# A change to a kernel

A Trainium2 kernel in raw Bass. Each change is traced through the code before it is run; then its result is given, and at the end why.

## The inputs

From the reference program:

~~~python
kernel_name = 'mk_seq_preln_d2_jaxref_r8_1499e8'
~~~

The reference program's inputs, by name, type and shape:

~~~text
L0_attn_hidden_states: float32 [4, 1024, 128]
L0_attn_wq: float32 [128, 128]
L0_attn_bq: float32 [128]
L0_attn_wk: float32 [128, 128]
L0_attn_bk: float32 [128]
L0_attn_wv: float32 [128, 128]
L0_attn_bv: float32 [128]
L0_attn_wo: float32 [128, 128]
L0_attn_bo: float32 [128]
L0_attn_wfq: float32 [128, 128]
L0_attn_bfq: float32 [128]
L0_attn_wfg: float32 [128, 128]
L0_attn_bfg: float32 [128]
L0_attn_up: float32 [16, 1, 8]
L0_attn_uz: float32 [16, 1, 8]
L0_ffn_gate_w: float32 [64, 128]
L0_ffn_gate_b: float32 [64]
L0_ffn_w1: float32 [64, 88, 128]
L0_ffn_w2: float32 [64, 128, 88]
L0_ffn_w3: float32 [64, 88, 128]
L0_ffn_ws1: float32 [176, 128]
L0_ffn_ws2: float32 [128, 176]
L0_ffn_ws3: float32 [176, 128]
L1_attn_ln1_g: float32 [128]
L1_attn_ln1_b: float32 [128]
L1_attn_wq: float32 [128, 128]
L1_attn_wk: float32 [128, 128]
L1_attn_wv: float32 [128, 128]
L1_attn_wo: float32 [128, 128]
L1_attn_bo: float32 [128]
L1_attn_ln2_g: float32 [128]
L1_attn_ln2_b: float32 [128]
L1_attn_w_ff1: float32 [128, 512]
L1_attn_b_ff1: float32 [512]
L1_attn_w_ff2: float32 [512, 128]
L1_attn_b_ff2: float32 [128]
L1_attn_w_d: float32 [128, 128]
L1_attn_b_d: float32 [128]
L1_ffn_router_w: float32 [8, 128]
L1_ffn_gate_w: float32 [8, 128, 256]
L1_ffn_gate_b: float32 [8, 256]
L1_ffn_up_w: float32 [8, 128, 256]
L1_ffn_up_b: float32 [8, 256]
L1_ffn_down_w: float32 [8, 256, 128]
L1_ffn_down_b: float32 [8, 128]
~~~

## The kernel

This version passes the check below. Parts that the changes do not touch are left out, as marked.

~~~python
from contextlib import ExitStack, contextmanager
import concourse.bass as bass
from concourse import mybir
F32 = mybir.dt.float32
F32R = mybir.dt.float32r
BF16 = mybir.dt.bfloat16
I32 = mybir.dt.int32
U32 = mybir.dt.uint32
ALU = mybir.AluOpType
ACT = mybir.ActivationFunctionType
X_AXIS = mybir.AxisListType.X
P = 128
D = 128
B, S = 4, 1024
NT = B * S // P
TB = S // P
# ... lines 17 to 23 left out
LS = 2
# ... lines 25 to 45 left out
def project_batches(nc, t, sem, ps):
    ctx = ExitStack()
    with ctx:
# ... lines 49 to 66 left out
        X, tp, qraw, kraw, vtok, cohi, colo = (t[n] for n in ("X", "tp", "qraw", "kraw", "vtok", "cohi", "colo"))
# ... lines 68 to 82 left out
        def _(sp):
            def rows(b):
                sp.dma_start(X[:, b * TB:(b + 1) * TB, :],
# ... lines 86 to 129 left out
        def _(dve):
            def statistics(b):
                dve.wait_ge(rows_in[b], 16)
                s = Steps(dve, st_own, b * STAT_STEPS, alone=True)
                for i in range(b * TB, (b + 1) * TB):
                    s.done(dve.bn_stats(stats[:, i, :], X[:, i, :]))
# ... lines 136 to 142 left out
            def normalise(b):
# ... lines 144 to 146 left out
                for i in range(TB):
                    n = b * TB + i
                    last = dve.tensor_scalar(xn[:, b % 2, i, :], X[:, n, :], mv[:, n, 0:1], rstd[:, n:n + 1],
# ... lines 150 to 373 left out
    def __init__(self, events, after=None, b=None):
        self.events, self.after = sorted(events, key=lambda x: x[0]), after
# ... lines 376 to 398 left out
def attend(nc, t, sem, ps):
    ctx = ExitStack()
    with ctx:
# ... lines 402 to 428 left out
        def maxima(w, steps):
            lo = HS * (w - 1) - LEAD
            out = []
            for j in range(GH * HT * 2):
                k, r = divmod(j, 4)
                if k in steps:
                    out.append((lo + k + (0.1, 0.2, 0.6, 0.7)[r], "X", w,
# ... lines 436 to 464 left out
        for r in (first_ring, batch0, ring_of(1, False, False)):
            assert all(x[1] == "X" for x in r.events[-Ring.BANKS:])
# ... lines 467 to 523 left out
        def _(e):
            def event(b, ring, n):
# ... lines 526 to 538 left out
                elif kind == "X":
# ... lines 540 to 619 left out
        def _(dve):
# ... lines 621 to 631 left out
            def event(b, ring, n):
# ... lines 633 to 647 left out
                elif kind == "X":
# ... lines 649 to 662 left out
CH = 4
# ... lines 664 to 667 left out
N_TOK = B * S
# ... lines 669 to 707 left out
def project_and_gate(nc, t, sem, ps):
    ctx = ExitStack()
    with ctx:
# ... lines 711 to 727 left out
        X, att, mr, keys = t["X"], t["att"], t["mr"], t["keys"]
# ... lines 729 to 753 left out
        def _(pool):
            pool.wait_ge(loaded, LOADED)
            def bias(c):
                xc = X[:, of_chunk(c), :]
                pool.tensor_tensor(xc, xc, bo[:].unsqueeze(1).broadcast_to([P, CH, D]), ALU.add)\
# ... lines 759 to 905 left out
        def _(dve):
            Steps(dve, own).do(dve.memset(zero[:], 0.0))
            def add_projection(c):
                dve.wait_ge(proj, c + 1)
                dve.wait_ge(biased, c + 1)
                xc = X[:, of_chunk(c), :]
                dve.tensor_tensor(xc, xc, ps[6][:].rearrange("p (k d) -> p k d", k=CH),
                                  ALU.add).then_inc(added, 1)
            def statistics(c):
# ... lines 915 to 917 left out
                for i in tiles:
                    s.done(dve.bn_stats(stats[:, i, :], X[:, i, :]))
# ... lines 920 to 926 left out
            def normalise(c):
# ... lines 928 to 930 left out
                for k in range(CH):
                    i = c * CH + k
                    last = dve.tensor_scalar(xrow[:, c % XR, k, 0:D], X[:, i, :], mr[:, i, 0:1], mr[:, i, 1:2],
# ... lines 934 to 975 left out
            def finish(c):
                dve.wait_ge(down, c + 1)
                xc = X[:, of_chunk(c), :]
                dve.tensor_tensor(xc, xc, ps[6][:].rearrange("p (k d) -> p k d", k=CH),
# ... lines 980 to 1120 left out
def picked_rows(t, sb, sem):
    t["yk"] = [sb(f"yk{i}", [P, CH, K0 * D]) for i in range(EARLY_ROWS)]
    t["yk_in"] = [sem(f"p7_rows_loaded_{i}") for i in range(PICKED)]
def load_picked(sp, t, c):
    y = t["ybuf"].rearrange("(c k p s) d -> c p k (s d)", k=CH, p=P, s=K0)
    sp.dma_start(t["yk"][c % PICKED][:], y[c]).then_inc(t["yk_in"][c % PICKED], 16)
# ... lines 1127 to 1335 left out
def combine_and_attend(nc, t, sem, ps):
    ctx = ExitStack()
    with ctx:
# ... lines 1339 to 1346 left out
        t["yk"] += [sb(f"yk{i}", [P, CH, K0 * D]) for i in range(EARLY_ROWS, YB)]
        yk, ld = t["yk"], t["yk_in"]
# ... lines 1349 to 1362 left out
        X, XO, mr = t["X"], t["XO"], t["mr"]
# ... lines 1364 to 1388 left out
        def _(pool):
            def add_pairs(c):
                pool.wait_ge(ld[c % YB], 16 * (c // YB + 1))
                y = yk[c % YB]
# ... lines 1393 to 1398 left out
            for i in range(NC + 4):
                if there(i - 1):
                    c = i - 1
                    pool.wait_ge(xo_r, (c + 1) * CH)
                    xc = XO[:, tiles(c), :]
                    pool.tensor_tensor(xc, xc, bo[:].unsqueeze(1).broadcast_to([P, CH, D]), ALU.add)\
# ... lines 1405 to 1429 left out
        def _(e):
            e.wait_ge(ld8, LOADED)
            def sum_rows(c):
# ... lines 1433 to 1438 left out
                for s in range(n):
                    last = e.matmul(ps[0][:], t["ident"][:], yk[c % YB][:, :, s * D:(s + 1) * D],
# ... lines 1441 to 1516 left out
        def _(a):
            a.wait_ge(ld8, LOADED)
            def normalise(c, part):
                for k in part:
                    tile = c * CH + k
                    a.activation(XO[:, tile, :], X[:, tile, :], ACT.Identity,
                                 bias=shift[:, tile:tile + 1], scale=rv[:, 0, tile:tile + 1]).then_inc(xo_r, 1)
            def normalise_twice(c):
                a.wait_ge(rst, c + 1)
                for k in range(CH):
                    tile = c * CH + k
                    last = a.activation(h[:, c % 2, k, :], X[:, tile, :], ACT.Identity,
# ... lines 1529 to 1579 left out
        def _(dve):
            dve.wait_ge(ld8, LOADED)
            def add_rows(c):
                dve.wait_ge(summed, c + 1)
                xc = X[:, tiles(c), :]
                dve.tensor_tensor(xc, xc, ps[0][:].rearrange("p (k d) -> p k d", k=CH),
                                  ALU.add).then_inc(xs, 1)
                dve.wait_ge(xs, c + 1)
                for k in range(CH):
                    dve.bn_stats(stats[:, c * CH + k, :], X[:, c * CH + k, :]).then_inc(stat, 1)
# ... lines 1590 to 1634 left out
            def add(b):
                dve.wait_ge(projected, b + 1)
                dve.wait_ge(biased, (b + 1) * CB)
                for c in range(CB):
                    xc = XO[:, b * TB + c * CH:b * TB + (c + 1) * CH, :]
                    dve.tensor_tensor(xc, xc, ps[6 + c][:].rearrange("p (k d) -> p k d", k=CH),
# ... lines 1641 to 1691 left out
def feed_and_experts(nc, t, sem, ps):
    ctx = ExitStack()
    with ctx:
# ... lines 1695 to 1699 left out
        CPS, LIST = NC // LS, N_TOK // LS
# ... lines 1701 to 1704 left out
        rw, before, ones, slot0, tok2, tilenum, fills, biases, ld10 = (t["w10"][n] for n in (
            "rw", "before", "ones", "slot0", "tok2", "tilenum", "fills", "biases", "loaded"))
        LOADED10 = 16 * len(t["w10"]["transfers"])
        w_high, w_low, w_down = (t["w7"][n] for n in ("high", "low", "down"))
        X, XO, mr = t["X"], t["XO"], t["mr"]
# ... lines 1710 to 1720 left out
        inchunk = sb("inchunk7", [P, E1])
        place = sb("place7", [P, NT, 8])
        slot = sb("slot7", [P, NT, 2], I32)
        count, tiles, upto = sb("count7", [P, E1]), sb("tiles7", [P, E1]), sb("upto7", [P, E1])
        nil = sb("nil7", [P, E1])
        above, past = sb("above7", [P, E1, NT // LS]), sb("past7", [P, TPS, E1])
        whose, base, begin = sb("whose7", [P, TPS]), sb("base7", [P, LS, TPS]), sb("begin7", [P, TPS])
        whose_i, begin_i = sb("whose7i", [P, LS, TPS], I32), sb("begin7i", [P, LS, TPS], I32)
        b_high, b_low = (sb(n, [P, BROW * E1 // P], F32R) for n in ("bias_high", "bias_low"))
        brow = sb("brow", [P, BROW * E1], F32R)
        one2 = sb("one2", [P, P], F32R)
        mx, ex, den, pw = sb("mx7", [P, NT]), sb("ex7", [P, NT, E1]), sb("den7", [P, NT]), sb("pw7", [P, 2, NT])
        xg = sb("xg7", [P, XB, SLOT])
        xh, xl = sb("xh7", [P, 2, P], F32R), sb("xl7", [P, 2, P], F32R)
        sil, hid, hidT = (sb(n, [P, 2, F1]) for n in ("sil7", "hid7", "hidT7"))
        yo, dest = sb("yo7", [P, YB, D]), sb("dest7", [P, 2 * YB], I32)
        nrm, turned, hts, f1, gl, xoturned, xots, d1, xs, stat, own, rst, xb_r = (
            sem("p9_" + n) for n in (
                "normed", "turned", "turned_copied", "ff1_done", "gelu_done", "xo_turned", "xo_copied",
                "product_done", "x_added", "stats", "dve_steps", "rstd_ready", "x_biased"))
        rep_r, cbm, cb_r, begun, w2turned, w2ts, wfdm, wfd_r = (sem("p9_" + n) for n in (
            "bf2_spread", "bias_product", "bias_ready", "begun", "w2_turned", "w2_copied", "w2d_product",
            "w2d_ready"))
        rown, rturned, rts, lgm, ranked, pown, kown = (sem("p10_" + n) for n in (
            "row_normed", "row_turned", "row_copied", "logits", "ranked", "pick_steps", "key_steps"))
        scat = [sem(f"p10_rows_out_{i}") for i in range(RB)]
        counted, town, exd, wown, bsplit, brow_in, one_r = (sem("p10_" + n) for n in (
            "counted", "table_steps", "exp_done", "weight_steps", "bias_split", "bias_rows_in",
            "ones_ready"))
        xld = [sem(f"p11_tile_in_{i}") for i in range(XB)]
        yout = [sem(f"p11_tile_out_{i}") for i in range(YB)]
        xturned, xhs, xls, up, sl, hd, hturned, hTs, dn, yo_r, dest_r = (sem("p11_" + n) for n in (
            "turned", "high", "low", "up_done", "silu_done", "hidden_ready", "hidden_turned", "hidden_copied",
            "down_done", "y_ready", "dest_ready"))
        yld = [sem(f"p12_pairs_in_{i}") for i in range(4)]
        first_r, both_r, st = (sem("p12_" + n) for n in ("first_added", "both_added", "stored"))
        late_r, scaled = sem("p12_late_added"), sem("p12_late_scaled")
        assert LS == 2 and CPS == 4
        block = ctx.enter_context(nc.Block())
        PICK_STEPS, KEY_STEPS, TABLE_STEPS, MEAN_STEPS = 4 + 2 * CH, 6 + CH, 14, CH + 1
        pairs = t["ypair"].rearrange("(c k p s) d -> c p k (s d)", k=CH, p=P, s=2)
        out = t["out"].rearrange("b (n k p) d -> (b n) p k d", k=CH, p=P)
        yk = XO[:].rearrange("p (b k) d -> p b (k d)", b=4).rearrange("p b (k d) -> p b k d", k=CH)
        OUT_ROWS = 16 * 2 * CH
        ALL_TILES = LS * TPS
        used = lambda n, of, i: (n - i + of - 1) // of
        row_bank = lambda c: ps[6] if c <= FIRST_LATE else ps[1]
        rank_bank = lambda c: ps[2] if c < FIRST_LATE else ps[1]
        @block.sync
        def _(sp):
            for s in t["spent7"]:
                sp.sem_clear(s)
            sp.wait_ge(bsplit, 2)
            sp.wait_ge(one_r, 4)
            for i, part in enumerate((b_high, b_low)):
                sp.dma_start(f32(brow[i:i + 1, :]).rearrange("a (p n) -> a p n", p=P), f32(part[:]))\
                    .then_inc(brow_in, 16)
            def load_tile(s, j):
                n = s * TPS + j
                at = sp.value_load(begin_i[0:1, s, j:j + 1], min_val=0, max_val=SLOT_ROWS - P)
                if n >= XB:
                    sp.wait_ge(xturned, n - XB + 1)
                    sp.wait_ge(dest_r, n - XB + 1)
                sp.dma_start(xg[:, n % XB, :], t["slots"][bass.ds(at, P), :]).then_inc(xld[n % XB], 16)
            def result_in(c):
                if c % CPS == 0:
                    for i in range(YB):
                        sp.wait_ge(yout[i], 16 * used((c // CPS + 1) * TPS, YB, i))
                sp.dma_start(yk[:, c % 4, :, :], pairs[c]).then_inc(yld[c % 4], 16)
            for s in range(LS):
                for i in range(RB):
                    sp.wait_ge(scat[i], OUT_ROWS * ((s + 1) * CPS // RB))
                sp.wait_ge(town, (s + 1) * TABLE_STEPS)
                for j in range(TPS):
                    if s and j >= TPS - 20 and (j - TPS + 20) % 5 == 0:
                        result_in((s - 1) * CPS + (j - TPS + 20) // 5)
                    load_tile(s, j)
            for c in range(CPS):
                sp.wait_ge(both_r, (c + 1) * CH)
                sp.dma_start(out[c], X[:, c * CH:(c + 1) * CH, :]).then_inc(st, 16)
# ... lines 1801 to 1807 stand in the diff
        def _(pool):
            pool.memset(f32(one2[:]), 0.0).then_inc(one_r, 1)
            pool.memset(f32(brow[:]), 0.0).then_inc(one_r, 1)
            pool.memset(total[:], 0.0).then_inc(one_r, 1)
            pool.wait_ge(one_r, 3)
            pool.memset(f32(one2[0:2, :]), 1.0).then_inc(one_r, 1)
            pool.wait_ge(cb_r, 1)
            for c in range(NC):
                cs = slice(c * CH, (c + 1) * CH)
                pool.tensor_tensor(X[:, cs, :], X[:, cs, :], cb[:].unsqueeze(1).broadcast_to([P, CH, D]),
                                   ALU.add).then_inc(xb_r, 1)
            def rstd(c):
                v = mr[:, c * CH:(c + 1) * CH, 1]
                pool.wait_ge(own, (c + 1) * MEAN_STEPS)
                pool.tensor_tensor(v, v, t["neg_half"][:, 0:CH], ALU.pow).then_inc(rst, 1)
            def send(c, k, a):
                if (k, a) == (0, 0):
                    pool.wait_ge(kown, (c + 1) * KEY_STEPS)
                    stand_alone(pool)
                pool.indirect_dma_start(
                    out=t["slots"],
                    out_offset=bass.IndirectOffsetOnAxis(ap=slot[:, c * CH + k, a:a + 1], axis=0),
                    in_=rows[:, c % RB, k, :], in_offset=None).then_inc(scat[c % RB], 16)
            def result_out(n):
                pool.wait_ge(yo_r, n + 1)
                pool.wait_ge(dest_r, n + 1)
                stand_alone(pool)
                pool.indirect_dma_start(
                    out=t["ypair"],
                    out_offset=bass.IndirectOffsetOnAxis(ap=dest[:, n % (2 * YB):n % (2 * YB) + 1], axis=0),
                    in_=yo[:, n % YB, :], in_offset=None, bounds_check=2 * N_TOK - 1,
                    oob_is_err=False).then_inc(yout[n % YB], 16)
            for c in range(NC + 2):
                if 0 <= c - 2 < NC:
                    rstd(c - 2)
                if 0 <= c - 4 < FIRST_LATE:
                    for k in range(CH):
                        for a in range(2):
                            send(c - 4, k, a)
            for n in range(ALL_TILES):
                c, at = FIRST_LATE + n // (2 * CH), n % (2 * CH)
                if c < NC:
                    send(c, at // 2, at % 2)
                result_out(n)
            for i in range(YB):
                pool.wait_ge(yout[i], 16 * used(ALL_TILES, YB, i))
        @block.tensor
        def _(e):
            e.wait_ge(ld, LOADED)
            def turn(c):
                e.wait_ge(nrm, c + 1)
                if c:
                    e.wait_ge(hts, c)
                for k in range(CH):
                    last = e.transpose(ps[0][:, k * P:(k + 1) * P], h[:, c % 2, k, :], t["ident"][:])
                last.then_inc(turned, 1)
            def turn_sources(c):
                if c >= 4:
                    e.wait_ge(rts, c - 3)
                if c:
                    e.wait_ge(xots, c)
                for k in range(CH):
                    last = e.transpose(ps[6][:, k * P:(k + 1) * P], XO[:, c * CH + k, :], t["ident"][:])
                last.then_inc(xoturned, 1)
            def hidden(c):
                e.wait_ge(hts, c + 1)
                for n in range(NF):
                    if c:
                        e.wait_ge(gl, (c - 1) * NF + n + 1)
                    if n == 0 and c >= 4:
                        e.wait_ge(pown, (c - 4) * PICK_STEPS + 1)
                    if n == 1 and c >= 5:
                        e.wait_ge(kown, (c - 5) * KEY_STEPS + 1)
                    e.matmul(ps[1 + n][:], wf1[:, n * P:(n + 1) * P], hT[:, c % 2, :], start=True,
                             stop=True).then_inc(f1, 1)
            def turn_rows(c):
                e.wait_ge(rown, c + 1)
                if c <= FIRST_LATE:
                    e.wait_ge(xots, min(c + 4, NC))
                elif c == FIRST_LATE + 1:
# ... lines 1888 to 1907 left out
            def ranks(c, at):
# ... lines 1909 to 1921 left out
                e.matmul(r.rearrange("p (k e) -> p k e", e=E1), ones[:],
                         total[:, c // CPS:c // CPS + 1, :].broadcast_to([P, CH, E1]), start=False, stop=True)\
# ... lines 1924 to 1948 left out
            def count_tokens(l, at):
                e.wait_ge(kown, ((l + 1) * CPS - 1) * KEY_STEPS + 2)
# ... lines 1951 to 2031 left out
                    if n + 1 < ALL_TILES:
                        expert_of(n + 1)
                if 0 <= n - 1 < ALL_TILES:
                    turn_hidden(n - 1)
                if 0 <= n - 2 < ALL_TILES:
                    down(n - 2)
                if n + 2 < ALL_TILES:
                    turn_tile(n + 2)
                if n == 0:
                    ranks(5, NC)
                elif n == 1:
                    turn_rows(6)
                elif n == 2:
                    logits(6, NC)
                elif n == 3:
                    turn_rows(7)
                elif n == 4:
                    ranks(6, NC)
                elif n == 5:
                    logits(7, NC)
                elif n == 7:
                    ranks(7, NC)
                elif n == 9:
                    count_tokens(1, ps[1])
        @block.scalar
        def _(a):
            a.wait_ge(ld, LOADED)
            def turned_rows(c):
                a.wait_ge(turned, c + 1)
                if c >= 2:
                    a.wait_ge(f1, (c - 1) * NF)
                a.activation(hT[:, c % 2, :], ps[0][:], ACT.Identity, bias=lncol[:, 1:2],
                             scale=lncol[:, 0:1]).then_inc(hts, 1)
            def turned_sources(c):
                a.wait_ge(xoturned, c + 1)
                if c >= 2:
                    a.wait_ge(d1, c - 1)
                a.activation(xoT[:, c % 2, :], ps[6][:], ACT.Copy).then_inc(xots, 1)
            def hidden(c):
                if c >= 2:
                    a.wait_ge(d1, c - 1)
                for n in range(NF):
                    a.wait_ge(f1, c * NF + n + 1)
                    a.activation(f[:, c % 2, n, :], ps[1 + n][:], ACT.Gelu_apprx_tanh,
                                 bias=bf1[:, n:n + 1]).then_inc(gl, 1)
            def router_rows(c):
                a.wait_ge(rturned, c + 1)
                if c:
                    a.wait_ge(lgm, c)
                a.activation(xfT[:], row_bank(c)[:], ACT.Copy).then_inc(rts, 1)
            turned_rows(0)
            turned_sources(0)
            a.wait_ge(w2turned, 1)
            a.activation(wf2T[:], ps[5][:], ACT.Copy).then_inc(w2ts, 1)
            for c in range(NC + 1):
                if 0 <= c - 3 < NC:
                    router_rows(c - 3)
                if c < NC:
                    hidden(c)
                if c == 0:
                    a.wait_ge(wfdm, 1)
                    a.activation(wfd[:], ps[5][:], ACT.Copy).then_inc(wfd_r, 1)
                if c + 1 < NC:
                    turned_rows(c + 1)
                    turned_sources(c + 1)
            def high(n):
                a.wait_ge(xturned, n + 1)
                if n >= 2:
                    a.wait_ge(up, n - 1)
                a.activation(xh[:, n % 2, :], ps[0][:, 0:P], ACT.Copy, bias=1.0).then_inc(xhs, 1)
            def silu(n):
                a.wait_ge(up, n + 1)
                if n >= 2:
                    a.wait_ge(hd, n - 1)
                a.activation(sil[:, n % 2, :], ps[2 + n % 2][:, 0:F1], ACT.Silu).then_inc(sl, 1)
            def hidden_rows(n):
                a.wait_ge(hturned, n + 1)
                if n >= 2:
                    a.wait_ge(dn, n - 1)
                a.activation(hidT[:, n % 2, :], ps[4 + n % 2][:, 0:F1], ACT.Copy).then_inc(hTs, 1)
# ... lines 2112 to 2118 stand in the diff
            for n in range(2):
                high(n)
            for n in range(ALL_TILES + 1):
                if n < ALL_TILES:
                    silu(n)
                if n:
                    hidden_rows(n - 1)
                if n + 2 < ALL_TILES:
                    high(n + 2)
                if n == 1:
                    router_rows(6)
                elif n == 3:
                    router_rows(7)
                elif n == 14:
                    a.wait_ge(wown, 2)
                    a.activation(ex[:], ex[:], ACT.Exp).then_inc(exd, 1)
            for c in range(CPS, NC):
                scale_second(c)
        @block.vector
        def _(dve):
            dve.wait_ge(ld, LOADED)
            dve.tensor_copy(bf2rep[:], bf2[:].broadcast_to([P, P])).then_inc(rep_r, 1)
            def normalise(c):
                if c >= 2:
                    dve.wait_ge(turned, c - 1)
                for k in range(CH):
                    tile = c * CH + k
                    last = dve.tensor_scalar(h[:, c % 2, k, :], XO[:, tile, :], mr[:, tile, 0:1],
                                             mr[:, tile, 1:2], ALU.subtract, ALU.mult)
                last.then_inc(nrm, 1)
            def add_product(c):
                dve.wait_ge(d1, c + 1)
                dve.wait_ge(xb_r, c + 1)
                xc = X[:, c * CH:(c + 1) * CH, :]
                dve.tensor_tensor(xc, xc, ps[5 + 2 * (c % 2)][:].rearrange("p (k d) -> p k d", k=CH),
                                  ALU.add).then_inc(xs, 1)
                dve.wait_ge(xs, c + 1)
                for k in range(CH):
                    dve.bn_stats(stats[:, c * CH + k, :], X[:, c * CH + k, :]).then_inc(stat, 1)
                dve.wait_ge(stat, (c + 1) * CH)
                cs = slice(c * CH, (c + 1) * CH)
                s = Steps(dve, own, c * MEAN_STEPS, alone=True)
                for k in range(CH):
                    s.done(dve.bn_aggr(mr[:, c * CH + k, :], stats[:, c * CH + k, :]))
                s.settle()
                s.done(dve.tensor_scalar(mr[:, cs, 1], mr[:, cs, 1], EPS, None, ALU.add))
                assert s.n == MEAN_STEPS
            def normalise_rows(c):
                dve.wait_ge(rst, c + 1)
                if c >= RB:
                    dve.wait_ge(scat[c % RB], OUT_ROWS * (c // RB))
                for k in range(CH):
                    tile = c * CH + k
                    last = dve.tensor_scalar(rows[:, c % RB, k, 0:D], X[:, tile, :], mr[:, tile, 0:1],
                                             mr[:, tile, 1:2], ALU.subtract, ALU.mult)
                last.then_inc(rown, 1)
            def pick(c):
                s = Steps(dve, pown, c * PICK_STEPS, alone=True)
                cs = slice(c * CH, (c + 1) * CH)
                dve.wait_ge(lgm, c + 1)
                s.do(dve.tensor_copy(lg[:, cs, :], ps[1][:, 0:CH * E1].rearrange("p (k e) -> p k e", e=E1)))
                for k in range(CH):
                    s.done(dve.max(best[:, k, :], lg[:, c * CH + k, :]))
                s.settle()
                s.do(dve.memset(best[:, :, 2:8], 3.0e38))
                for k in range(CH):
                    s.done(dve.match_replace(left[:, k, :], best[:, k, :], lg[:, c * CH + k, :], -3.0e38))
                s.settle()
                s.do(dve.tensor_tensor(mask[:, cs, :], left[:], lg[:, cs, :], ALU.not_equal))
                if c:
                    dve.wait_ge(kown, (c - 1) * KEY_STEPS + 2)
                s.done(dve.reduce_sum(inchunk[:], mask[:, cs, :].rearrange("p k e -> p e k"), X_AXIS))
                assert s.n == PICK_STEPS, s.n
            def places(c):
                s = Steps(dve, kown, c * KEY_STEPS, alone=True)
                cs, l = slice(c * CH, (c + 1) * CH), c // CPS
                dve.wait_ge(ranked, c + 1)
                s.done(dve.tensor_tensor(key[:, cs, :], rank_bank(c)[:, 0:CH * E1].rearrange("p (k e) -> p k e", e=E1),
                                         slot0[:].rearrange("p (k e) -> p k e", e=E1), ALU.add))
                s.do(dve.tensor_tensor(total[:, l, :], total[:, l, :], inchunk[:], ALU.add))
# ... lines 2199 to 2218 left out
                return ap.unsqueeze(1).broadcast_to([P, TPS, E1])
            def table(l, at):
                s = Steps(dve, town, l * TABLE_STEPS)
                dve.wait_ge(counted, l + 1)
                M = NT // LS
                s.do(dve.tensor_copy(count[:], at[:, 0:E1]))
                s.do(dve.tensor_tensor(above[:], count[:].unsqueeze(2).broadcast_to([P, E1, M]),
                                       fills[:, 0:M].unsqueeze(1).broadcast_to([P, E1, M]), ALU.is_gt))
                s.do(dve.reduce_sum(tiles[:], above[:], X_AXIS))
                s.do(dve.tensor_tensor_scan(upto[:], tiles[:], nil[:], 0.0, ALU.add, ALU.add))
                s.done(dve.tensor_tensor(past[:], tilenum[:].unsqueeze(2).broadcast_to([P, TPS, E1]),
                                         per_expert(upto[:]), ALU.is_ge))
                s.do(dve.tensor_scalar(tiles[:], tiles[:], -float(P), float(LIST), ALU.mult, ALU.add))
                s.do(dve.reduce_sum(whose[:], past[:], X_AXIS))
                s.do(dve.tensor_tensor(past[:], past[:], per_expert(tiles[:]), ALU.mult))
                s.done(dve.reduce_sum(begin[:], past[:], X_AXIS))
                s.do(dve.tensor_scalar(base[:, l, :], whose[:], float(LIST), None, ALU.mult))
                s.done(dve.scalar_tensor_tensor(out=begin[:], in0=tilenum[:], scalar=float(P), in1=begin[:],
                                                op0=ALU.mult, op1=ALU.add))
                s.do(dve.tensor_scalar(whose[:], whose[:], float(E1 - 1), None, ALU.min))
                s.done(dve.tensor_scalar(begin_i[:, l, :], begin[:], float(l * SET_ROWS), None, ALU.add))
                s.do(dve.tensor_copy(whose_i[:, l, :], whose[:]))
                assert s.n == TABLE_STEPS, s.n
            def over(ap):
                return ap.unsqueeze(2).broadcast_to([P, NT, E1])
            def exponents():
                s = Steps(dve, wown)
                s.do(dve.reduce_max(mx[:], lg[:], X_AXIS))
                s.done(dve.tensor_tensor(ex[:], lg[:], over(mx[:]), ALU.subtract))
            def shares():
                s = Steps(dve, wown, 2)
                dve.wait_ge(exd, 1)
                s.do(dve.reduce_sum(den[:], ex[:], X_AXIS))
                s.do(dve.reciprocal(den[:], den[:]))
                s.do(dve.tensor_tensor(ex[:], ex[:], over(den[:]), ALU.mult))
                s.done(dve.tensor_tensor(ex[:], ex[:], mask[:], ALU.mult))
            def shares_of_two():
                s = Steps(dve, wown, 6)
                s.settle()
                s.do(dve.reduce_sum(den[:], ex[:], X_AXIS))
                s.do(dve.tensor_scalar(den[:], den[:], 1e-9, None, ALU.add))
                s.do(dve.reciprocal(den[:], den[:]))
                s.done(dve.tensor_tensor(ex[:], ex[:], over(den[:]), ALU.mult))
            def share(a):
                s = Steps(dve, wown, 10 + 3 * a)
                s.settle()
                s.do(dve.tensor_tensor(lg[:], key[:], over(place[:, :, 1 - a]), ALU.is_equal))
                s.do(dve.tensor_tensor(lg[:], lg[:], ex[:], ALU.mult))
                s.done(dve.reduce_sum(pw[:, a, :], lg[:], X_AXIS))
            def low(n):
                dve.wait_ge(xhs, n + 1)
                if n >= 2:
                    dve.wait_ge(up, n - 1)
                dve.scalar_tensor_tensor(out=xl[:, n % 2, :], in0=ps[0][:, 0:P], scalar=1.0, in1=f32(xh[:, n % 2, :]),
                                         op0=ALU.add, op1=ALU.subtract).then_inc(xls, 1)
                dve.wait_ge(xld[n % XB], 16 * (n // XB + 1))
                d, (l, j) = n % (2 * YB), divmod(n, TPS)
                dve.scalar_tensor_tensor(out=dest[:, d:d + 1], in0=xg[:, n % XB, D:D + 1],
                                         scalar=base[:, l, j:j + 1], in1=xg[:, n % XB, D + 1:D + 2],
                                         op0=ALU.is_le, op1=ALU.add).then_inc(dest_r, 1)
            def hidden(n):
                dve.wait_ge(sl, n + 1)
                if n >= 2:
                    dve.wait_ge(hturned, n - 1)
                dve.tensor_tensor(hid[:, n % 2, :], sil[:, n % 2, :], ps[2 + n % 2][:, F1:2 * F1], ALU.mult)\
                    .then_inc(hd, 1)
            def result(n):
                dve.wait_ge(dn, n + 1)
                if n >= YB:
                    dve.wait_ge(yout[n % YB], 16 * (n // YB))
                dve.tensor_copy(yo[:, n % YB, :], ps[6 + n % 2][:, 0:D]).then_inc(yo_r, 1)
            def add_pair(c, a, done):
                dve.wait_ge(wown, 16)
                dve.wait_ge(yld[c % 4], 16 * (c // 4 + 1))
                for k in range(CH):
                    tile = c * CH + k
                    if a:
                        dve.wait_ge(first_r, tile + 1)
                    dve.scalar_tensor_tensor(out=X[:, tile, :], in0=yk[:, c % 4, k, a * D:(a + 1) * D],
                                             scalar=pw[:, a, tile:tile + 1], in1=X[:, tile, :],
# ... lines 2299 to 2308 stand in the diff
                if 0 <= c - 2 < NC:
                    add_product(c - 2)
                if c + 1 < NC:
                    normalise(c + 1)
                if c == 0:
                    split_biases()
                if 0 <= c - 4 < NC:
                    places(c - 4)
                if 0 <= c - 3 < NC:
                    pick(c - 3)
                if 0 <= c - 2 < NC:
                    normalise_rows(c - 2)
            add_product(NC - 1)
            for n in range(2):
                low(n)
            for n in range(ALL_TILES + 2):
                if n < ALL_TILES:
                    hidden(n)
                if 0 <= n - 2:
                    result(n - 2)
                if n + 2 < ALL_TILES:
                    low(n + 2)
                if n == 0:
                    places(5)
                    normalise_rows(7)
                elif n == 2:
                    pick(6)
                elif n == 4:
                    places(6)
                elif n == 5:
                    pick(7)
                elif n == 7:
                    places(7)
                elif n == 9:
                    table(1, ps[1])
                elif n == 13:
                    exponents()
                elif n == 16:
                    shares()
                elif n == 18:
                    shares_of_two()
                elif n in (20, 22):
                    share((n - 20) // 2)
                at = n - ALL_TILES + 4 * CPS
                if 0 <= at < 4 * CPS and at % 2 == 0:
                    if at % 4 == 0:
                        add_pair(at // 4, 0, first_r)
                    else:
                        add_pair(at // 4, 1, both_r)
            for c in range(CPS, NC):
                add_late(c)
def network(nc, t):
    with ExitStack() as ctx:
        def sb(name, shape, dt=F32, c=ctx):
            return c.enter_context(nc.sbuf_tensor(name, shape, dt))
        def sem(name):
            return ctx.enter_context(nc.semaphore(name))
        @contextmanager
        def passing():
            with ExitStack() as c:
                made = []
                def new(name):
                    made.append(c.enter_context(nc.semaphore(name)))
                    return made[-1]
                yield new, made
        psum = ctx.enter_context(nc.psum_tensor("psum", [P, 4096], F32))
        ps = [psum[:, i * 512:(i + 1) * 512] for i in range(8)]
        t["tp"] = t["bank01"] = psum[:, 0:1024]
        t["bank67"] = psum[:, 3072:4096]
        t["bank23"], t["bank45"] = psum[:, 1024:2048], psum[:, 2048:3072]
        t["scores"] = psum[:, 0:2048].rearrange("p (a b c) -> p a b c", a=2, b=2)
        ident = sb("ident", [P, P])
        t["X"] = sb("X", [P, NT, D])
        t["mv"], t["mr"] = sb("mv_all", [P, 2, NT]), sb("mean_rstd", [P, NT, 2])
        t["neg_half"] = sb("neg_half", [P, NT])
        t["stat_sem"], t["keys_in"] = sem("p3_stats"), sem("p4_keys_in")
        t["ident_dram"], t["ident_sb"] = t["ident"], ident
        t["ident"] = ident
        t["w4"] = gate_weights(t, sb, sem)
        t["keys"] = sb("keys", [P, HALF_GROUPS])
# ... lines 2389 to 2487 left out
~~~

## The check

Each version is built for the chip and then run in the instruction-level simulator with its race detector on. The run must end, and the outputs must be finite and agree with the reference within bounds. A version can fail by a data race, a semaphore race, a deadlock, NaN or inf, wrong values, a read of memory that it has not written, or a refusal by the build. The simulator fills memory that was never written with NaN and refuses most reads of bytes that still belong to an earlier tile. The race detector takes semaphore waits and drains, with what follows from them, as order. Queue order serves between TensorE's matmuls and transposes, except in the row-tile case below; on another engine it does not order a compute instruction's write after an earlier compute instruction's read, whatever the distance. It also counts as data races, when nothing orders them, two engines on one PSUM bank and 32-partition quadrant, reads included; two matmuls from different row tiles of one tiling mode into one bank and quadrant; and two Pool instructions in which different Q7 cores both read or both write the same 16 partitions, the cores being counted from each operand's start partition. A wait on an engine's compute instruction covers its earlier compute instructions. Most reads of SBUF or PSUM bytes last written under another tensor's name are refused, padding included.

## Change 1, to the kernel above

~~~diff
--- before.py
+++ after.py
@@ -1801,7 +1801,7 @@
             for c in range(CPS, NC):
                 result_in(c)
             for c in range(CPS, NC):
-                sp.wait_ge(late_r, c - CPS + 1)
+                sp.wait_ge(late_r, 2 * (c - CPS + 1))
                 sp.dma_start(out[c], X[:, c * CH:(c + 1) * CH, :]).then_inc(st, 16)
             sp.wait_ge(st, 16 * NC)
         @block.gpsimd
@@ -2112,7 +2112,7 @@
             def scale_second(c):
                 a.wait_ge(wown, 16)
                 a.wait_ge(yld[c % 4], 16 * (c // 4 + 1))
-                for k in range(CH):
+                for k in range(1, CH):
                     y = yk[:, c % 4, k, D:2 * D]
                     last = a.activation(y, y, ACT.Copy, scale=pw[:, 1, c * CH + k:c * CH + k + 1])
                 last.then_inc(scaled, 1)
@@ -2299,10 +2299,14 @@
                                              op0=ALU.mult, op1=ALU.add).then_inc(done, 1)
             def add_late(c):
                 add_pair(c, 0, first_r)
+                tile = c * CH
+                dve.scalar_tensor_tensor(out=X[:, tile, :], in0=yk[:, c % 4, 0, D:2 * D],
+                                         scalar=pw[:, 1, tile:tile + 1], in1=X[:, tile, :],
+                                         op0=ALU.mult, op1=ALU.add).then_inc(late_r, 1)
                 dve.wait_ge(first_r, (c + 1) * CH)
                 dve.wait_ge(scaled, c - CPS + 1)
-                xc = X[:, c * CH:(c + 1) * CH, :]
-                dve.tensor_tensor(xc, xc, yk[:, c % 4, :, D:2 * D], ALU.add).then_inc(late_r, 1)
+                xc = X[:, tile + 1:tile + CH, :]
+                dve.tensor_tensor(xc, xc, yk[:, c % 4, 1:CH, D:2 * D], ALU.add).then_inc(late_r, 1)
             for c in range(NC + 1):
                 if c == NC:
                     table(0, ps[0])
~~~

### Trace

1. The hunks, in order.
- SP: the wait before each late output store changes from `late_r >= c - CPS + 1` to `2 * (c - CPS + 1)`.
- ACT `scale_second`: `for k in range(1, CH)`, so the second half of `yk[:, c % 4, 0, :]` is no longer scaled in place; `scaled` still gets one increment per chunk.
- DVE `add_late`: a new `scalar_tensor_tensor` on `X[:, c * CH, :]`, reading `yk[:, c % 4, 0, D:2 * D]` and `pw[:, 1, tile:tile + 1]`, increments `late_r`. The closing `tensor_tensor` shrinks to X tiles tile+1 to tile+3 and increments `late_r` again.

2. SP counts. NC = 8 and CPS = 4, so late chunks are c = 4..7. Each `add_late` gives two increments: totals 2, 4, 6, 8. The waits ask for 2, 4, 6, 8. Could chunk 5's first increment stand in for chunk 4's second? All increments come from DVE, whose queue the Trainium skill ("PSUM — Partial Sum Buffer") calls strict FIFO. Value 2 belongs to chunk 4's closing add, and value 3 follows it. Every wait is reachable, so the loop does not hang. The store of four tiles follows the closing add, and a wait on that instruction covers the earlier ones.

3. ACT. For c = 4 the loop now runs k = 1, 2, 3. `last` is the k = 3 activation and `last.then_inc(scaled, 1)` gives 1; DVE waits `scaled >= c - CPS + 1` = 1. For c = 7 the value is 4 and the wait is 4. Does anything read tile 0's second half expecting a scaled value? The closing add reads `yk[:, c % 4, 1:CH, D:2 * D]` only, and the new instruction applies `pw[:, 1, tile]` itself. The arithmetic is X + yk0·pw0 + yk1·pw1 once for every tile, as before.

4. Inputs of the new instruction other than X. `add_pair(c, 0, first_r)` first runs `dve.wait_ge(wown, 16)` and `dve.wait_ge(yld[c % 4], 16 * (c // 4 + 1))`; for c = 4 that is yld[0] >= 32. Both stand earlier on the DVE queue, so `pw` and the loaded yk rows are ready. ACT writes only k = 1..3 of that slot, so the unscaled k = 0 bytes have no competing ACT write. Shapes are [128, 128] fp32 with a [128, 1] scalar, all in SBUF, the form `add_pair` already builds. The operand starts are all partition 0, so no quadrant trouble arises.

5. X of the new instruction. For c = 4, `add_pair(4, 0, first_r)` issues four instructions:
- k = 0: reads X[:, 16, :], writes X[:, 16, :], first_r to 17;
- k = 1: tile 17, first_r to 18;
- k = 2: tile 18, first_r to 19;
- k = 3: tile 19, first_r to 20.
With a = 0 the branch `if a: dve.wait_ge(first_r, tile + 1)` is not taken. Next comes the new instruction with `in1=X[:, tile, :]` and `out=X[:, tile, :]`, tile = 16. Is there a wait on first_r >= 17 between? `dve.wait_ge(first_r, (c + 1) * CH)`, that is >= 20, stands after the new instruction, not before it. The waits in `add_pair` are on `wown` and `yld`, which say nothing of the k = 0 instruction.

6. Could distance close it? Three DVE instructions separate the two accesses. The Trainium skill ("VectorE: DVE Perf Modes") says that DRAIN does not make a same-engine read-after-write safe. It also says that one intervening DVE op removed the measured stale read, so on silicon the number may well come out right. The check is stricter: only waits and drains give order, and on an engine other than TensorE the queue does not order a write after an earlier read at any distance. The k = 0 instruction reads X[:, 16, :] and the new one writes those same bytes with no wait between. That pair is unordered whatever is made of the read-after-write. The same holds at c = 5 (tile 20), c = 6 (tile 24) and c = 7 (tile 28), on every schedule.

7. The closing add. It reads and writes tiles 17..19 for c = 4, after first_r >= 20 and `scaled` >= 1. Those tiles are disjoint from the new instruction's tile 16, so this place closes. The two-operand `tensor_tensor` with views [128, 3, 128] on both sides matches in shape.

8. Weighing. Counts, shapes, values and yk traffic all hold; no deadlock or wrong arithmetic was found. The remaining fault is certain: the new update of X[:, c * CH, :] follows `add_pair`'s update of the same tile with the first_r wait placed one instruction too late. The forecast is a data race on X in SBUF, first met at chunk 4, tile 16.

Verdict before the run: it fails with a data race (chance of passing: 4 in 100).

### Result

The version failed with a data race.

~~~text
RaceCondition: Single-core race (core 0)
READ(X) without proper synchronization with prior op WRITE(X) which is DVE instruction #2731, but this READ is only synchronized with DVE instructions through #2730.
Prior Instruction I-23884 : DVE TensorScalarPtr wait:S[p12_pairs_in_0]>=32 out=[dt.float32@X_set+2048:[[4096, 128], [1, 128]]] in=[dt.float32@XO_set:[[4096, 128], [1, 128]], dt.float32@pw7_set+16:[[64, 128], [1, 1]], dt.float32@X_set+2048:[[4096, 128], [1, 128]]] op0=AluOpType.mult reverse0=False op1=AluOpType.add reverse1=False apply_transpose=False is_tensor_scalar_addr=False is_scalar_tensor_tensor=True is_tensor_tensor_scan=False negate_second_output=False  update:S[p12_first_added]++1
Current Instruction I-23888 : DVE TensorScalarPtr out=[dt.float32@X_set+2048:[[4096, 128], [1, 128]]] in=[dt.float32@XO_set+128:[[4096, 128], [1, 128]], dt.float32@pw7_set+48:[[64, 128], [1, 1]], dt.float32@X_set+2048:[[4096, 128], [1, 128]]] op0=AluOpType.mult reverse0=False op1=AluOpType.add reverse1=False apply_transpose=False is_tensor_scalar_addr=False is_scalar_tensor_tensor=True is_tensor_tensor_scan=False negate_second_output=False  update:S[p12_late_added]++1
~~~

## Trying a fix

Step 5 of the trace found this fault. I-23884 is the k = 0 instruction of `add_pair(4, 0, first_r)`, DVE #2731, writing X+2048, tile 16; I-23888 is the new instruction reading it, synchronized only through #2730. A wait for `first_r` at `tile + 1` has to stand before the new instruction.

~~~diff
--- before.py
+++ after.py
@@ -2301,4 +2301,5 @@
                 add_pair(c, 0, first_r)
                 tile = c * CH
+                dve.wait_ge(first_r, tile + 1)
                 dve.scalar_tensor_tensor(out=X[:, tile, :], in0=yk[:, c % 4, 0, D:2 * D],
                                          scalar=pw[:, 1, tile:tile + 1], in1=X[:, tile, :],
~~~

For chunk 4 the wait asks `first_r` >= 17, which the k = 0 instruction supplies; chunks 5 to 7 ask 21, 25 and 29. It orders both the read and the write of that tile. The later wait for `(c + 1) * CH` still covers the other tiles. No count changes and no deadlock arises. The remaining risk is the `late_r` wait on SP, now met by two DVE increments per chunk, which complete in order and whose last one covers the earlier. Chance of passing: 90 in 100.

The patched version passed the check.

The run confirms the added wait, and with it the doubled `late_r` counts and the split between VectorE and ScalarE; it does not show what a chip does, as the patched version was not run on one. The patch cures the fault: the new instruction starts only after the k = 0 update of its tile has completed. It takes back no part of the change. The wait need not be exactly `tile + 1`: moving the existing wait for `(c + 1) * CH` above the new instruction would also order the pair.

## Why change 1 failed

The deciding rule is the check's: waits and drains, with what follows from them, give order, and VectorE queue order does not stand in for them. Before the change, the wait for `(c + 1) * CH` preceded the only later update of the four tiles. The Trainium skill's VectorE page, as step 6 notes, makes a right value on a chip likely; it measured other instruction pairs and gives no guarantee.

The trace in hindsight. The forecast was right. Step 5 decided it, by finding that the `first_r` wait "stands after the new instruction, not before it". Step 6 leaned on write-after-read order, whereas the message reports the read after the write; both concern the same two instructions, and neither order was there. The patched version differs only by the added wait, so its pass supports steps 2, 3, 4 and 7: the `late_r` counts, the `scaled` counts, the unscaled yk half and the closing add over three tiles.

To carry over. When an accumulation into a tile is inserted between an earlier update of that tile on VectorE and the existing wait for it, check that a wait covering the earlier update, or a drain, stands before the new instruction, since instructions in between do not count as order for the check.
